# A change to a kernel

A Trainium2 kernel in raw Bass. Each change is traced through the code before it is run; then its result is given, and at the end why.

## The inputs

From the reference program:

~~~python
kernel_name = 'mk_macaron_d2_jaxref_r8_16f5ef'
~~~

The reference program's inputs, by name, type and shape:

~~~text
L0_attn_x: float32 [2, 2048, 128]
L0_attn_ln_w: float32 [128]
L0_attn_ln_b: float32 [128]
L0_attn_in_proj_w: float32 [772, 128]
L0_attn_conv_w: float32 [512, 4]
L0_attn_conv_b: float32 [512]
L0_attn_dt_bias: float32 [4]
L0_attn_A_log: float32 [4]
L0_attn_D: float32 [4]
L0_attn_norm_w: float32 [256]
L0_attn_out_proj_w: float32 [128, 256]
L0_ffn_weight: float32 [128, 128]
L0_ffn_gate_w: float32 [8, 128]
L0_ffn_lora_U: float32 [8, 16, 128]
L0_ffn_lora_V: float32 [8, 128, 16]
L1_attn_Wq: float32 [128, 128]
L1_attn_bq: float32 [128]
L1_attn_Wk: float32 [128, 128]
L1_attn_bk: float32 [128]
L1_attn_Wv: float32 [128, 128]
L1_attn_bv: float32 [128]
L1_attn_Wp: float32 [128, 128]
L1_attn_bp: float32 [128]
L1_ffn_gate_w: float32 [8, 128]
L1_ffn_experts_gate_up: float32 [8, 352, 128]
L1_ffn_experts_down: float32 [8, 128, 176]
L1_ffn_shared_gate_w: float32 [352, 128]
L1_ffn_shared_up_w: float32 [352, 128]
L1_ffn_shared_down_w: float32 [128, 352]
L1_ffn_shared_expert_gate_w: float32 [1, 128]
~~~

## The kernel

This version passes the check below. Parts that the changes do not touch are left out, as marked.

~~~python
from contextlib import ExitStack
from itertools import accumulate
import numpy as np
import concourse.bass as bass
import concourse.mybir as mybir
from concourse.alu_op_type import AluOpType as ALU
ACT = mybir.ActivationFunctionType
F32 = mybir.dt.float32
BF16 = mybir.dt.bfloat16
U32 = mybir.dt.uint32
I32 = mybir.dt.int32
AX = mybir.AxisListType
P = 128
BATCH, SEQ, DM = 2, 2048, 128
TILES_PER_BLOCK = 4
T4 = range(TILES_PER_BLOCK)
BT = TILES_PER_BLOCK * P
NBLK = BATCH * SEQ // BT
BLK_PER_BATCH = SEQ // BT
E0, RANK = 8, 16
UG = E0 * RANK + E0
HEADS, HDIM, DSTATE, DCONV = 4, 64, 128, 4
DINNER = HEADS * HDIM
XBC_CHUNKS = (DINNER + 2 * DSTATE) // P
CH_B, CH_C = DINNER // P, DINNER // P + 1
HALO = DCONV - 1
CHUNKS = 3
PRES, KEPT = 2, 6
FOLDED = [(2, 3), (2, 3)]
TAPPED = [tuple(c for c in range(XBC_CHUNKS) if c not in folded) for folded in FOLDED]
# ... lines 31 to 34 left out
SCH = 3
SCW = -(-ISHARED // (2 * SCH)) * 2
GATES = E1 + 1
ROUNDS = 2
SIZES = (4, 4, 4, 2, 2)
GROUPS = range(len(SIZES))
START = [0, *accumulate(SIZES)]
GROUP_OF = [g for g in GROUPS for _ in range(SIZES[g])]
NT = [n * TILES_PER_BLOCK for n in SIZES]
MAXT = [(TOPK * n * P + E1 * (P - 1)) // P for n in NT]
PAIRS = [-(-n // 2) for n in MAXT]
PAIR0 = [0, *accumulate(PAIRS)]
PAIR_OF = [(g, t) for g in GROUPS for t in range(PAIRS[g])]
MOST_NT, MOST_T = max(NT), max(MAXT)
SXS = 6
FOURS0 = [0, *accumulate(TOPK * n for n in SIZES)]
SENT = DM + 2
EMPTY_ROWS = 15
SPARE = EMPTY_ROWS * P + 2
EMPTY_LOADS = [-(-n // EMPTY_ROWS) for n in MAXT]
AHEADS, ADIM = 16, 8
QKV = 3 * DM
VW = QKV + 1
ND = DM + AHEADS
FFN0_W = (P, DM, UG, DM)
PROJ_W = (XBC_CHUNKS * P, DINNER + HEADS, XBC_CHUNKS * DCONV, XBC_CHUNKS, 1, 1)
SCAN_W = (HEADS, HEADS, HEADS, DINNER // P, DINNER // P * DM, P, P)
# ... lines 62 to 67 stand in the diff
CHUNK_AT = [29.3, 29.3, 29.3, 29.3, 29.3, 29.3, 29.3, 29.3]
GAP = 4.9
TAP_STEP = -4.07
FOLD_AT = 35.0
FINISH_AT = [12.7, 12.7, 12.7, 12.7, 12.7, 12.7, 12.7, 12.7]
AGAIN = [3.26, 3.26, 3.26, 3.26, -3.7, 3.26, 3.26, 3.26]
GATED_AT = [25.2, 25.2, 25.2, 25.2, 25.2, 25.2, 25.2, 25.2]
SORTED_AT = [7.0, 7.0, 7.0, 7.0, 7.0]
PAIR_AT = [23.9, 23.9, 23.9, 23.9, 23.9]
PACE = 3.27
COMBINED_AT = [19.3, 19.3, 4.3, 4.3, 4.3]
KV_AT = [104.8, 147.8, 197.8, 141.8, 147.8, 135.8, 147.8, 150.8]
SECOND_AT = [176.0, 209.0, 208.0, 281.0, 431.0, 426.0, 545.0, 515.0]
GATED_AGAIN_AT = [37.0, 37.0, 37.0, 37.0, 47.0, 47.0, 47.0, 47.0]
TAPPED_BY = [sum(len(TAPPED[k // BLK_PER_BATCH]) for k in range(b)) for b in range(NBLK + 1)]
FOLDED_BY = [XBC_CHUNKS * b - n for b, n in enumerate(TAPPED_BY)]
CHUNK = [[t + at + GAP * j for j in T4] for t, at in zip(MAMBA, CHUNK_AT)]
FINISH = [t[3] + at for t, at in zip(CHUNK, FINISH_AT)]
FFN0 = sorted([(FIRST[b], 0, b) for b in range(NBLK)] + [(FINISH[b] + AGAIN[b], 1, b) for b in range(NBLK)])
SECOND = [175.7 + t for t in SECOND_AT]
GATED = [t + at for t, at in zip(FINISH + SECOND, GATED_AT + GATED_AGAIN_AT)]
SORTED = [GATED[START[g + 1] - 1] + SORTED_AT[g] for g in GROUPS]
SEND_AT = [150.0, 150.0, 150.0, 150.0, 150.0]
PAIR = [[SORTED[g] + PAIR_AT[g] + PACE * k for k in range(PAIRS[g])] for g in GROUPS]
COMBINED = [PAIR[g][-1] + COMBINED_AT[g] + 10.0 * (i - START[g]) for i, g in enumerate(GROUP_OF)]
KV = [COMBINED[b] + KV_AT[b] for b in range(4)] + [max(COMBINED[b] + KV_AT[b], SECOND[b - 4] + 16.0) for b in range(4, NBLK)]
FFN0_AT = {(again, b): i for i, (_, again, b) in enumerate(FFN0)}
SEMAPHORES = """
# ... lines 96 to 102 stand in the diff
sx0 sx1 sx2 sx3 sx4 sx5 e_tr e_xT e_gu e_silu e_h e_trh e_hT e_down e_y sent0 sent1 sent2 sent3 added c_add store
k_var k_rstd k_shift k_xn k_turn k_xT k_qkv k_bias k_sub k_exp k_k k_q k_ctx k_ctxsum k_cm
o_turn o_qT o_bias o_num o_div o_addq o_turn2 o_oT o_proj o_res
dve pool place
""".split()
WINDOW, COOLS, WARMS = 3.413, 0.57, 0.9
FILLED = 0.8
FILLER = 0.222
LATENCY, PE_LATENCY, TRANSFER, TABLE = 0.12, 0.25, 2.2, 1.3
ROWS, UNDER_WAY = 1.6, 4
LOADED = 200.0
class Signals:
    def __init__(self, sems):
        self.sems, self.times, self.step, self.began, self.now = sems, {n: [] for n in sems}, {}, 0.0, 0.0
        self.late, self.since, self.filled = LATENCY, 0.0, 0
    def up(self, name, by=1, late=None):
        self.step[name] = by
        self.times[name].append(self.now + (late or (self.late if by == 1 else TRANSFER)))
        return self.sems[name], by
    def when(self, name, value):
        if value < 1:
            return 0.0
        times, nth = self.times[name], -(-value // self.step.get(name, 1))
        return times[nth - 1] if nth <= len(times) else None
class Clock:
    def __init__(self):
        self.window, self.busy, self.speed = 0, 0.0, 0.5
# ... lines 130 to 145 left out
        self.engine, self.signals, self.seen = engine, signals, {}
    def wait_ge(self, name, value):
        if value > self.seen.get(name, 0):
            self.seen[name] = value
            assert self.signals.when(name, value) is not None or name == "const", (name, value)
            self.engine.wait_ge(self.signals.sems[name], value)
class Bank:
    def __init__(self, tile):
        self.tile, self.freed = tile, ("const", 0)
class Two:
    def __init__(self, tile, banks):
        self.tile, self.banks = tile, banks
    def frees(self, name, value):
        for bank in self.banks:
# ... lines 160 to 162 left out
        self.psum, self.signals, self.held = psum, signals, {}
        self.banks = [Bank(psum[:, n, :]) for n in range(8)]
    def free(self, n, begin=0.0):
        freed = [self.signals.when(*k.freed) for k in self.banks]
# ... lines 167 to 175 left out
    def tile(self, *key):
        return self.held[key].tile
# ... lines 178 to 180 left out
        before = {}
# ... lines 182 to 211 left out
        self.piece, self.before, self.done = piece, before, -1
# ... lines 213 to 221 left out
        self.banks = [(1 if name == "bank" else 2, n) for name, n in needs if name in ("bank", "two")]
# ... lines 223 to 241 left out
def build(nc, d, out):
    with ExitStack() as ctx:
        def sb(name, shape, dt=F32):
            return ctx.enter_context(nc.sbuf_tensor(name, shape, dt))
        def ring(name, shape, n=2, dt=F32):
            return [sb(f"{name}{i}", shape, dt) for i in range(n)]
        def turned(tiles):
            return [t[:, :, :].rearrange("p j c -> p (j c)") for t in tiles]
        S = Signals({name: ctx.enter_context(nc.semaphore(name)) for name in SEMAPHORES})
# ... lines 251 to 260 left out
        ident, w0, ug0, v0 = views(w_ffn0, *FFN0_W)
# ... lines 262 to 265 left out
        dt_bias, a_log, d_skip, norm_w, out_w, tri_incl, tri_strict = views(w_scan, *SCAN_W)
        out_w = rows_of(out_w, DINNER // P)
        w_gates = sb("w_gates", [P, sum(GATES_W)])
        first_key, gate1, below, tile_start, slot_tile, place, spare, sg_w, su_w, sd_w = views(w_gates, *GATES_W)
        below, sd_w, place = rows_of(below, E1), rows_of(sd_w, SCH), rows_of(place, TOPK)
        w_attn = sb("w_attn", [P, sum(ATTN_W)])
        head_mask, qkv_w, qkv_b, p_w, p_b = views(w_attn, *ATTN_W)
        a_exp = sb("a_exp", [P, HEADS])
        gu_w = sb("gu_w", [P, E1 * 2 * IEXP])
        d_w = sb("d_w", [IHALF, E1 * 2 * DM])
        banks = Banks(ctx.enter_context(nc.psum_tensor("psum", [P, 8, 512], F32)), S)
        LNW = 4 * 6 + 4 * 2 + 4 + 4 + 4
        f0_ln = ring("f0_ln", [P, LNW])
        f0_xn = ring("f0_xn", [P, 4, DM])
        f0_xT = turned(f0_xn)
        f0_ex = ring("f0_ex", [P, 2, 2, E0])
        f0_gg = ring("f0_gg", [P, 2, 2, E0])
        f0_mx = ring("f0_mx", [P, 3, 2, 2])
        f0_tg = ring("f0_tg", [P, 4, DM])
        f0_tT = turned(f0_tg)
        m_ln = ring("m_ln", [P, LNW + 4 + 4 + 4 + 4])
        m_xh = ring("m_xh", [P, HALO + BT])
        m_xb = [t[:, HALO:].rearrange("p (j c) -> p j c", j=4) for t in m_xh]
        m_xT = [t[:, HALO:] for t in m_xh]
        m_halo = ring("m_halo", [P, XBC_CHUNKS, HALO])
        m_pre = ring("m_pre", [P, HALO + BT], PRES)
        m_cv = ring("m_cv", [P, XBC_CHUNKS, BT])
        m_g = ring("m_g", [P, 4, DINNER])
# ... lines 294 to 302 stand in the diff
        m_gT = [t[:, :, :].rearrange("p j c -> p (j c)").rearrange("p (c t) -> p c t", t=BT) for t in m_g]
        state = ring("state", [P, DINNER])
        state_q = sb("state_q", [P, DINNER])
        g_ln = ring("g_ln", [P, LNW])
        g_xn = ring("g_xn", [P, 4, SENT], KEPT)
        g_xT = ring("g_xT", [P, BT])
        g_g = ring("g_g", [P, 4, 4 * E1 + 4])
        g_s = ring("g_s", [P, 8, 4])
        s_sg = ring("s_sg", [P, SCH, BT])
        r_chosen = ring("r_chosen", [P, TOPK, MOST_NT * E1])
        r_score = ring("r_score", [P, MOST_NT])
        r_any = ring("r_any", [P, (MOST_NT + 1) * E1], dt=BF16)
        r_slot = ring("r_slot", [P, TOPK, MOST_NT], dt=U32)
        r_expert = ring("r_expert", [P, MOST_T], dt=I32)
        r_before = sb("r_before", [P, 2, (MOST_NT + 1) * E1], BF16)
        r_rank = sb("r_rank", [P, MOST_NT * E1])
        r_e = sb("r_e", [P, 4, E1])
        r_ee = sb("r_ee", [P, max(MOST_NT, E1, MOST_T) * E1])
        r_st = sb("r_st", [P, 3, max(TOPK * MOST_NT, MOST_T)])
        e_sx = ring("e_sx", [P, 2, SENT], SXS)
        e_xT = [t[:, :, 0:DM] for t in e_sx]
        e_h = ring("e_h", [P, 2 * 2 * P])
        e_hT = e_h
        e_y = ring("e_y", [P, 2, DM], 4)
        c_ys = sb("c_ys", [P, 2, TILES_PER_BLOCK, TOPK, DM])
        c_y = [c_ys[:, n, :, :, :] for n in range(2)]
        unused = c_ys[:, :, :, :, :].rearrange("p n j k c -> p (n j k c)")[:, 0:EMPTY_ROWS * SENT]
        k_ln = ring("k_ln", [P, LNW])
        k_xn = ring("k_xn", [P, 4, DM])
        k_xT = turned(k_xn)
        k_qkv = ring("k_qkv", [P, 4, VW])
        k_st = sb("k_st", [P, 3, 4 * 2 * AHEADS])
        a_q = ring("a_q", [P, 4, DM], BLK_PER_BATCH)
        a_ctx = ring("a_ctx", [P, DM + 1])
        a_cm = ring("a_cm", [P, DM + AHEADS])
        fold_w = {c: a_q[n] for n, c in enumerate(SCALED)}
        o_di = ring("o_di", [P, 2, 2, AHEADS])
# ... lines 340 to 344 left out
        carried = lambda k: k - -(-k // (SEQ // P))
# ... lines 346 to 348 left out
        def heads(ap, h=HEADS):
            return ap.rearrange("p (h c) -> p h c", h=h)
        def per_head(ap):
            return ap.unsqueeze(2).broadcast_to([P, HEADS, HDIM])
# ... lines 353 to 373 left out
        def kept(b):
            return list(enumerate(TAPPED[b // BLK_PER_BATCH], TAPPED_BY[b]))
        def left(b, n):
            return 0 if b % BLK_PER_BATCH == 0 else TAPPED_BY[b - 1] + n + 1
        def folded(b):
            return list(enumerate(FOLDED[b // BLK_PER_BATCH], FOLDED_BY[b]))
# ... lines 380 to 384 left out
        def tensor_program(e, on):
# ... lines 386 to 391 left out
            def transposes(bank, src, n=4, rows=P):
                for j in range(n):
                    last = e.transpose(bank.tile[0:rows, j * P:(j + 1) * P], src(j), ident[:, :])
# ... lines 395 to 436 left out
            def mamba(b):
                T, s, first = MAMBA[b], b % 2, b % BLK_PER_BATCH == 0
                xT, cv, dtt = m_xT[s], m_cv[s], m_dt[s]
                dt3 = dtt[:, :, :].rearrange("p k (j h) -> p k j h", h=HEADS)
# ... lines 441 to 447 left out
                for j in T4:
                    yield T + 9.5 + j * 0.6, 0.43, ("bank", 1), ("m_z", 4 * b + j), ("w_proj", 16), ("m_xT", b + 1), ("m_out", b - 1), ("m_gated", 4 * b - 4)
# ... lines 450 to 454 left out
                    e.matmul(bank.tile[:, 0:DINNER + HEADS], xT[:, j * P:(j + 1) * P], zdt_w[:, :],
                             start=True, stop=True).then_inc(*S.up("m_z"))
                    bank.freed = ("m_dtraw", 4 * b + j + 1)
                for n, (k, c) in enumerate(kept(b)):
                    yield T + 12.0 + TAP_STEP * n, 0.86, ("bank", 1), ("m_xbc", k), ("m_Y", 4 * b - 4), ("m_conv", k + 1 - PRES)
                    bank = banks.take(("m_xbc", k))
                    on.wait_ge(*bank.freed)
                    e.matmul(bank.tile[:, :], xbc_w[:, c * P:(c + 1) * P], xT[:, :],
                             start=True, stop=True).then_inc(*S.up("m_xbc"))
                    bank.freed = ("m_tap", k + 1)
                for n, (k, c) in enumerate(folded(b)):
                    yield T + FOLD_AT + 3.6 * n, 3.43, ("bank", 1), ("w_fold", len(SCALED)), ("m_fold", k), ("m_cvf", k - 1)
                    bank = banks.take(("m_fold", k))
                    on.wait_ge(*bank.freed)
                    keep_busy(bank)
                    on.wait_ge("w_fold", len(SCALED))
                    for tap in range(DCONV):
                        last = e.matmul(bank.tile[:, :], fold_w[c][:, tap, :], m_xh[s][:, tap:tap + BT],
                                        start=(tap == 0), stop=(tap == DCONV - 1))
                    last.then_inc(*S.up("m_fold"))
                    bank.freed = ("m_cvf", k + 1)
                yield T + 20.0, 0.66, ("bank", 1), ("m_y", 4 * b - 4), ("w_scan", 16), ("const", 3), ("m_dta", b + 1)
                bank = banks.take(("m_sums", b))
                on.wait_ge(*bank.freed)
                keep_busy(bank)
                on.wait_ge("w_scan", 16)
                on.wait_ge("const", 3)
                on.wait_ge("m_dta", b + 1)
                n = 4 * HEADS
                e.matmul(bank.tile[:, 0:n], tri_incl[:, :], dtt[:, 9, :], start=True, stop=True)
# ... lines 485 to 491 stand in the diff
                cv = m_cv[s]
# ... lines 493 to 500 stand in the diff
                on.wait_ge("m_cv", TAPPED_BY[b + 1] - (CH_C in TAPPED[b // BLK_PER_BATCH]))
                on.wait_ge("m_cvf", FOLDED_BY[b + 1] - (CH_C in FOLDED[b // BLK_PER_BATCH]))
                transposes(bank, lambda c: cv[:, c, tok], 3).then_inc(*S.up("m_tr"))
                bank.freed = ("m_xt", k + 1)
                bank = banks.take(("m_G", k))
                on.wait_ge(*bank.freed)
                on.wait_ge("m_cv", TAPPED_BY[b + 1])
                on.wait_ge("m_cvf", FOLDED_BY[b + 1])
                e.matmul(bank.tile[:, 0:P], cv[:, CH_B, tok], cv[:, CH_C, tok],
                         start=True, stop=True).then_inc(*S.up("m_G"))
# ... lines 511 to 519 stand in the diff
                on.wait_ge(*bank.freed)
                keep_busy(bank)
                on.wait_ge("m_xds", k + 1)
                e.matmul(bank.tile[:, 0:DINNER], ch[:, 2 * P:3 * P], ch[:, 6 * P:8 * P],
                         start=True, stop=True).then_inc(*S.up("m_S"))
                bank.freed = ("m_state", k + 1)
                yield (t + 4.5, 1.26, ("bank", 1), ("m_M", k + 1), ("m_xdt", k + 1),
                       ("m_state", 0 if first and j == 0 else k))
                bank = banks.take(("m_Y", k))
                on.wait_ge(*bank.freed)
                keep_busy(bank)
                if not (first and j == 0):
                    on.wait_ge("m_state", k)
                    e.matmul(bank.tile[:, DINNER:2 * DINNER], cv[:, CH_C, tok], state[(k + 1) % 2][:, :],
                             start=True, stop=True)
                on.wait_ge("m_M", k + 1)
                on.wait_ge("m_xdt", k + 1)
                for h in range(HEADS):
                    c = slice(h * HDIM, (h + 1) * HDIM)
                    last = e.matmul(bank.tile[:, c], m_et[k % 2][:, h, :],
                                    ch[:, 4 * P + h * HDIM:4 * P + (h + 1) * HDIM], start=True, stop=True)
                last.then_inc(*S.up("m_Y"))
                bank.freed = ("m_y", k + 1)
                yield None
            def finish(b):
                T, s = FINISH[b], b % 2
                for c in range(DINNER // P):
                    yield T + 0.5 * c, 0.43, ("bank", 1), ("m_gturn", 2 * b + c), ("m_gated", 4 * b + 4)
                    bank = banks.take(("m_gT", 2 * b + c))
                    on.wait_ge(*bank.freed)
                    keep_busy(bank)
                    on.wait_ge("m_gated", 4 * b + 4)
# ... lines 552 to 708 left out
            def attn_out(b):
# ... lines 710 to 717 left out
                bank.freed = ("o_qT", b + 1)
                yield T + 1.5, 0.96, ("two", 1), ("o_proj", b), ("o_qT", b + 1), ("k_cm", b // BLK_PER_BATCH + 1)
# ... lines 720 to 723 left out
                on.wait_ge("o_qT", b + 1)
                on.wait_ge("k_cm", b // BLK_PER_BATCH + 1)
                for j in T4:
                    last = e.matmul(two.banks[j // 2].tile[:, (j % 2) * ND:(j % 2 + 1) * ND], o_qT[:, j * P:(j + 1) * P],
# ... lines 728 to 736 left out
                bank.freed = ("o_oT", b + 1)
                yield T + 9.0, 0.88, ("bank", 1), ("o_oT", b + 1)
# ... lines 739 to 741 left out
                on.wait_ge("o_oT", b + 1)
                for j in T4:
                    last = e.matmul(bank.tile[:, j * P:(j + 1) * P], o_oT[:, j * P:(j + 1) * P], p_w[:, :],
# ... lines 745 to 753 left out
        def vector_program(e, on):
# ... lines 755 to 777 left out
            def ffn0(i):
# ... lines 779 to 794 left out
                wide = lambda ap: ap.unsqueeze(3).broadcast_to([P, 2, 2, E0])
# ... lines 796 to 808 left out
                for k in range(2):
                    last = e.tensor_tensor(f0_tg[s][:, 2 * k:2 * k + 2, :].rearrange("p j (e r) -> p j e r", r=RANK),
                                           ug[:, k, :, 0:E0 * RANK].rearrange("p j (e r) -> p j e r", r=RANK),
                                           gg[:, k, :, :].unsqueeze(3).broadcast_to([P, 2, E0, RANK]), ALU.mult)
# ... lines 813 to 818 left out
            def mamba(b):
                T, s, first, x = MAMBA[b], b % 2, b % BLK_PER_BATCH == 0, blk(b)
                dtt, cv, g, ex = m_dt[s], m_cv[s], m_g[s], m_ex[s]
                dt3 = dtt[:, :, :].rearrange("p k (j h) -> p k j h", h=HEADS)
                row = lambda k: dtt[:, k, :]
# ... lines 824 to 832 left out
                e.scalar_tensor_tensor(shifted, mv[:, :, 0].unsqueeze(1).broadcast_to([P, 2, 4]), -1.0, rstd, ALU.mult, ALU.mult)
                e.tensor_scalar(grown, rstd[:, 0, :], 1.0, None, ALU.add).then_inc(*S.up("m_shift"))
                for j in T4:
                    yield T + 11.0 + 0.6 * j, 0.16, ("m_dtraw", 4 * b + j), ("m_silu_z", 4 * b + j + 1), ("m_gated", 4 * b - 4), ("w_scan", 16)
                    on.wait_ge("w_scan", 16)
                    on.wait_ge("m_gated", 4 * b - 4)
                    on.wait_ge("m_silu_z", 4 * b + j + 1)
                    e.tensor_tensor(dt3[:, 0, j, :], banks.tile("m_z", 4 * b + j)[:, DINNER:DINNER + HEADS], dt_bias[:, :],
# ... lines 841 to 848 left out
                own(e.reciprocal(row(4), row(3)))
                settled()
                own(e.scalar_tensor_tensor(row(5), row(2), ATANH[7], row(4), ALU.mult, ALU.mult))
                settled()
                own(e.scalar_tensor_tensor(row(6), row(5), 1.0 / ATANH[7] ** 2, row(5), ALU.mult, ALU.mult))
                settled()
                own(e.scalar_tensor_tensor(row(7), row(6), ATANH[6] / ATANH[7], row(6), ALU.add, ALU.mult))
                settled()
                for k in (5, 4, 3, 2, 1):
                    own(e.scalar_tensor_tensor(row(7), row(7), ATANH[k] / ATANH[7], row(6), ALU.add, ALU.mult))
                    settled()
                own(e.scalar_tensor_tensor(row(7), row(7), ATANH[0] / ATANH[7], row(5), ALU.add, ALU.mult))
                settled()
                own(e.scalar_tensor_tensor(row(8), row(0), 0.0, row(7), ALU.max, ALU.add))
                settled()
                on.wait_ge("a_exp", 1)
                e.scalar_tensor_tensor(dt3[:, 9, :, :], dt3[:, 8, :, :], -1.0, a_exp[:, :].unsqueeze(1).broadcast_to([P, 4, HEADS]),
                                       ALU.mult, ALU.mult).then_inc(*S.up("m_dta"))
                for n, (k, c) in enumerate(kept(b)):
                    yield T + 15.0 + TAP_STEP * n, 2.5, ("m_conv", k), ("m_tap", k + 1), ("m_halo_in", k + 1)
                    pre = m_pre[k % PRES]
                    on.wait_ge("m_tap", k + 1)
                    on.wait_ge("m_halo_in", k + 1)
                    for tap in range(HALO):
                        v = e.scalar_tensor_tensor(cv[:, c, :], pre[:, tap:tap + BT], conv_w[:, c, tap:tap + 1], cv[:, c, :],
                                                   ALU.mult, ALU.add)
                        if tap < HALO - 1:
# ... lines 876 to 881 stand in the diff
                yield None
            def chunk(b, j):
                first, ex = b % BLK_PER_BATCH == 0, m_ex[b % 2]
                t, k = CHUNK[b][j], 4 * b + j
                hj = slice(j * HEADS, (j + 1) * HEADS)
                ch, et = m_ch[k % CHUNKS], m_et[k % 2]
                xt, gm, x_d = ch[:, 0:3 * P], ch[:, 3 * P:4 * P], ch[:, 8 * P:10 * P]
                old, new = state[(k + 1) % 2], state[k % 2]
                yield t + 1.0, 0.28, ("m_G", k + 1)
                on.wait_ge("m_G", k + 1)
                e.tensor_tensor(gm, banks.tile("m_G", k)[:, 0:P], tri_incl[:, :], ALU.mult).then_inc(*S.up("m_gm"))
# ... lines 893 to 900 stand in the diff
                if first and j == 0:
                    on.wait_ge("m_stateq", carried(k))
                    e.tensor_copy(new[:, :], banks.tile("m_S", k)[:, 0:DINNER]).then_inc(*S.up("m_state"))
                else:
                    on.wait_ge("m_stateq", carried(k + 1))
                    e.tensor_tensor(new[:, :], state_q[:, :], banks.tile("m_S", k)[:, 0:DINNER],
                                    ALU.add).then_inc(*S.up("m_state"))
                yield t + 6.0, 1.27, ("m_Y", k + 1), ("m_dx", k + 1)
                ybank = banks.tile("m_Y", k)
                on.wait_ge("m_Y", k + 1)
                on.wait_ge("m_dx", k + 1)
                v = e.tensor_tensor(x_d, ybank[:, 0:DINNER], x_d, ALU.add)
                if not (first and j == 0):
                    own(v)
                    own(e.tensor_tensor(heads(xt[:, 0:DINNER]), heads(ybank[:, DINNER:2 * DINNER]),
                                        per_head(ex[:, 0, hj]), ALU.mult))
                    settled()
                    v = e.tensor_tensor(x_d, x_d, xt[:, 0:DINNER], ALU.add)
                v.then_inc(*S.up("m_y"))
                yield None
            def finish(b):
                T, s, x = FINISH[b], b % 2, blk(b)
                yield T + 5.0, 1.15, ("m_out", b + 1), ("m_rrms", b + 1), ("m_sum", b + 1)
                on.wait_ge("m_out", b + 1)
                on.wait_ge("m_rrms", b + 1)
                on.wait_ge("m_sum", b + 1)
                for j in T4:
# ... lines 928 to 931 left out
            def gates(i):
# ... lines 933 to 952 left out
                wide = lambda ap: ap.unsqueeze(2).broadcast_to([P, 4, E1])
                keys = first_key[:, :].unsqueeze(1).broadcast_to([P, 4, E1])
# ... lines 955 to 969 left out
                own(e.scalar_tensor_tensor(rest, chosen[0], -3.0e38, below, ALU.mult, ALU.add))
# ... lines 971 to 1008 left out
            def sort(g):
# ... lines 1010 to 1012 left out
                last_of = lambda ap, n: ap.unsqueeze(2).broadcast_to([P, ap.shape[1], n])
                among = lambda ap, n: ap.unsqueeze(1).broadcast_to([P, n, ap.shape[1]])
# ... lines 1015 to 1097 left out
            def attn_kv(b):
# ... lines 1099 to 1119 left out
                wide = lambda ap: ap.unsqueeze(3).broadcast_to([P, 4, ap.shape[2], ADIM])
# ... lines 1121 to 1125 left out
                yield (T + 14.0, 3.6, ("k_exp", b + 1), ("o_addq", b - BLK_PER_BATCH + 1),
                       ("o_turn", b - BLK_PER_BATCH + 1), ("m_fold", FOLDED_BY[NBLK]))
# ... lines 1128 to 1136 left out
                on.wait_ge("m_fold", FOLDED_BY[NBLK])
# ... lines 1138 to 1147 left out
                if nth == BLK_PER_BATCH - 1:
                    on.wait_ge("k_ctxsum", b + 1)
                    own(e.tensor_tensor(cm[:, 0:DM].rearrange("p (h c) -> p h c", c=ADIM),
                                        ctx_t[:, 0:DM].rearrange("p (h c) -> p h c", c=ADIM),
                                        head_mask[:, :].unsqueeze(2).broadcast_to([P, AHEADS, ADIM]), ALU.mult))
# ... lines 1153 to 1155 left out
            def attn_out(b):
# ... lines 1157 to 1164 left out
                on.wait_ge("m_Y", 4 * NBLK)
                for k in range(2):
                    last = e.tensor_tensor(o[:, 2 * k:2 * k + 2, :].rearrange("p j (h c) -> p j h c", c=ADIM),
                                           nd[:, k, :, 0:DM].rearrange("p j (h c) -> p j h c", c=ADIM),
                                           di[:, k, :, :].unsqueeze(3).broadcast_to([P, 2, AHEADS, ADIM]), ALU.mult)
# ... lines 1170 to 1183 left out
        def scalar_program(e, on):
            def normalise(dst, src, t, done):
                _, _, _, rstd, shifted = ln_parts(t)
                for j in T4:
                    last = e.activation(dst[:, j, :], src[:, j, :], ACT.Identity, scale=rstd[:, j:j + 1],
                                        bias=shifted[:, j:j + 1])
# ... lines 1190 to 1192 left out
            def ffn0(i):
# ... lines 1194 to 1202 left out
                yield T + 7.2, 0.23, "exp", ("f0_sub", i + 1)
                on.wait_ge("f0_sub", i + 1)
                ex = f0_ex[s][:, :, :, :]
                e.activation(ex, ex, ACT.Exp).then_inc(*S.up("f0_exp"))
# ... lines 1207 to 1210 left out
            def mamba(b):
                T, s, x = MAMBA[b], b % 2, blk(b)
                dtt, cv, g, ex = m_dt[s], m_cv[s], m_g[s], m_ex[s]
                _, _, rstd, shifted, _ = m_ln_parts(m_ln[s])
                yield T + 3.0, 1.65, ("m_shift", b + 1), ("m_xbc", TAPPED_BY[max(b - 1, 0)]), ("m_fold", FOLDED_BY[max(b - 1, 0)])
                on.wait_ge("m_shift", b + 1)
                on.wait_ge("m_xbc", TAPPED_BY[max(b - 1, 0)])
                on.wait_ge("m_fold", FOLDED_BY[max(b - 1, 0)])
                for j in T4:
                    last = e.activation(m_xb[s][:, j, :], x[:, j, :], ACT.Identity, scale=rstd[:, 1, j:j + 1],
                                        bias=shifted[:, 1, j:j + 1])
                last.then_inc(*S.up("m_xn"))
                yield (T + 8.7, 1.0, ("w_proj", 16), ("m_turn", b + 1), ("m_out", b - 1), ("const", 3), ("m_fold", FOLDED_BY[b]))
                on.wait_ge("w_proj", 16)
                on.wait_ge("m_turn", b + 1)
                on.wait_ge("m_fold", FOLDED_BY[b])
                if FOLDED[b // BLK_PER_BATCH] and b % BLK_PER_BATCH == 0:
                    on.wait_ge("const", 3)
                    e.activation(m_xh[s][:, 0:HALO], ones[:, 0:HALO], ACT.Copy, scale=0.0)
                if FOLDED[b // BLK_PER_BATCH] and b % BLK_PER_BATCH < BLK_PER_BATCH - 1:
                    e.activation(m_xh[1 - s][:, 0:HALO], banks.tile("m_x", b)[:, BT - HALO:], ACT.Identity, scale=ln_w[:, 0:1],
                                 bias=ln_b[:, 0:1])
                e.activation(m_xT[s][:, :], banks.tile("m_x", b)[:, :], ACT.Identity, scale=ln_w[:, 0:1],
                             bias=ln_b[:, 0:1]).then_inc(*S.up("m_xT"))
                for j in T4:
                    yield T + 10.2 + 0.6 * j, 0.38, "silu", ("m_silu_z", 4 * b + j), ("m_z", 4 * b + j + 1), ("m_out", b - 1)
                    on.wait_ge("m_out", b - 1)
                    on.wait_ge("m_z", 4 * b + j + 1)
                    e.activation(g[:, j, :], banks.tile("m_z", 4 * b + j)[:, 0:DINNER], ACT.Silu).then_inc(*S.up("m_silu_z"))
                for n, (k, c) in enumerate(kept(b)):
                    pre = m_pre[k % PRES]
                    yield (T + 12.5 + TAP_STEP * n, 1.3, ("m_tap", k), ("m_xbc", k + 1), ("m_conv", k + 1 - PRES), ("m_halo_out", k + 1 - PRES),
                           ("m_Y", 4 * b - 4))
                    bank = banks.tile("m_xbc", k)
                    on.wait_ge("m_xbc", k + 1)
                    on.wait_ge("m_conv", k + 1 - PRES)
                    on.wait_ge("m_halo_out", k + 1 - PRES)
                    e.activation(pre[:, HALO:HALO + BT], bank[:, :], ACT.Copy)
                    on.wait_ge("m_Y", 4 * b - 4)
                    e.activation(cv[:, c, :], bank[:, :], ACT.Identity, scale=conv_w[:, c, HALO:HALO + 1],
                                 bias=conv_b[:, c:c + 1]).then_inc(*S.up("m_tap"))
                yield T + 23.2, 0.21, "exp", ("m_sums", b + 1), ("m_y", 4 * b - 4), ("m_stateq", carried(4 * b - 4))
                on.wait_ge("m_sums", b + 1)
                on.wait_ge("m_y", 4 * b - 4)
                on.wait_ge("m_stateq", carried(4 * b - 4))
                e.activation(ex[:, :, :], banks.tile("m_sums", b)[:, 0:12 * HEADS].rearrange("p (k n) -> p k n", k=3),
                             ACT.Exp).then_inc(*S.up("m_exps"))
                yield None
            def residual(b):
                x = blk(b)
                _, _, _, shifted, grown = m_ln_parts(m_ln[b % 2])
                yield MAMBA[b] + 25.0, 1.65, ("m_xn", b + 1)
                on.wait_ge("m_xn", b + 1)
                for j in T4:
                    last = e.activation(x[:, j, :], x[:, j, :], ACT.Identity, scale=grown[:, j:j + 1],
                                        bias=shifted[:, 0, j:j + 1])
                last.then_inc(*S.up("m_sum"))
                yield None
            def softplus(b):
                dtt = m_dt[b % 2]
                yield MAMBA[b] + 13.6, 0.21, "exp", ("m_neg", b + 1)
                on.wait_ge("m_neg", b + 1)
                e.activation(dtt[:, 2, :], dtt[:, 1, :], ACT.Exp).then_inc(*S.up("m_spexp"))
                yield None
            def folds(b, k, c):
                cv = m_cv[b % 2]
                yield MAMBA[b] + 17.0, 0.7, "silu", ("m_fold", k + 1), ("m_Y", 4 * b - 4)
                on.wait_ge("m_fold", k + 1)
                on.wait_ge("m_Y", 4 * b - 4)
                e.activation(cv[:, c, :], banks.tile("m_fold", k)[:, :], ACT.Silu, bias=conv_b[:, c:c + 1]).then_inc(*S.up("m_cvf"))
                yield None
            def conv(b, n, k, c):
                cv = m_cv[b % 2]
                yield MAMBA[b] + (17.5 + TAP_STEP * n if n < 3 else 23.0), 0.63, "silu", ("m_conv", k + 1)
                on.wait_ge("m_conv", k + 1)
                e.activation(cv[:, c, :], cv[:, c, :], ACT.Silu).then_inc(*S.up("m_cv"))
                yield None
# ... lines 1288 to 1300 stand in the diff
                on.wait_ge("m_res", b - 1)
                on.wait_ge("m_sq", k)
                e.activation(m_sq[:, :], g[:, j, :], ACT.Square, accum_out=m_rs[s][:, 0, j:j + 1]).then_inc(*S.up("m_sq"))
                yield None
            def finish(b):
                T, s = FINISH[b], b % 2
                for c in range(DINNER // P):
                    k = 2 * b + c
                    yield T + 0.8 + 0.5 * c, 0.69, ("m_gT", k), ("m_gturn", 2 * b + 2), ("m_sq", 4 * b + 4)
                    on.wait_ge("m_gturn", 2 * b + 2)
                    on.wait_ge("m_sq", 4 * b + 4)
                    e.activation(m_gT[s][:, c, :], banks.tile("m_gT", k)[:, :], ACT.Copy,
                                 scale=norm_w[:, c:c + 1]).then_inc(*S.up("m_gT"))
                yield None
            def gates(i):
                T, s, b = GATED[i], i % 2, i % NBLK
                yield T + 3.0, 1.65, ("g_shift", i + 1), *given_out(i)
                for signal in given_out(i):
                    on.wait_ge(*signal)
                on.wait_ge("g_shift", i + 1)
                normalise(g_xn[i % KEPT][:, :, 0:DM], blk(b), g_ln[s], "g_xn")
                yield T + 4.7, 0.6, ("g_turn", i + 1), ("s_up", SCH * (i - 1))
                on.wait_ge("g_turn", i + 1)
                on.wait_ge("s_up", SCH * (i - 1))
                copy(g_xT[s][:, :], banks.tile("g_x", i)[:, :], "g_xT")
                yield T + 7.2, 0.29, "exp", ("g_sub", i + 1), ("s_res", i - 1)
                logits = banks.tile("g_logits", i)[:, 0:4 * GATES].rearrange("p (j e) -> p j e", e=GATES)
                on.wait_ge("g_sub", i + 1)
                on.wait_ge("s_res", i - 1)
                e.activation(g_s[s][:, 6, :], logits[:, :, E1], ACT.Exp, scale=-1.0).then_inc(*S.up("g_sgexp"))
                e.activation(g_g[s][:, 0, :], g_g[s][:, 0, :], ACT.Exp).then_inc(*S.up("g_exp"))
# ... lines 1332 to 1338 left out
            def experts(g, t):
# ... lines 1340 to 1355 left out
                for j in range(m):
                    last = e.activation(e_y[k % 4][:, j, :], banks.tile("e_y", k)[:, j * P:(j + 1) * P], ACT.Copy,
                                        scale=e_sx[k % SXS][:, j, DM + 1:DM + 2])
                last.then_inc(*S.up("e_y"))
                yield None
            def attn_kv(b):
# ... lines 1362 to 1369 left out
                yield T + 13.0, 1.06, "exp", ("k_sub", b + 1)
                qk = k_qkv[s][:, :, 0:2 * DM]
                on.wait_ge("k_sub", b + 1)
                e.activation(qk, qk, ACT.Exp).then_inc(*S.up("k_exp"))
                yield None
            def attn_out(b):
# ... lines 1376 to 1379 left out
                on.wait_ge("m_Y", 4 * NBLK)
                copy(o_qT[:, :], banks.tile("o_q", b)[:, :], "o_qT")
                yield T + 8.2, 0.6, ("o_turn2", b + 1)
                on.wait_ge("o_turn2", b + 1)
                copy(o_oT[:, :], banks.tile("o_o", b)[:, :], "o_oT")
                yield None
            def decays():
                yield MAMBA[0] + 3.5, 0.1, "exp", ("w_scan", 16)
                on.wait_ge("w_scan", 16)
                e.activation(a_exp[:, :], a_log[:, :], ACT.Exp).then_inc(*S.up("a_exp"))
# ... lines 1390 to 1400 left out
        def gpsimd_program(e, on):
# ... lines 1402 to 1410 left out
            def mamba(b):
                T, s, first, x = MAMBA[b], b % 2, b % BLK_PER_BATCH == 0, blk(b)
                dtt, ex, g, rs = m_dt[s], m_ex[s], m_g[s], m_rs[s]
                _, veps, rstd, _, _ = m_ln_parts(m_ln[s])
                yield T + 2.0, 1.64, ("m_var", b + 1)
                on.wait_ge("m_var", b + 1)
                on.wait_ge("const", 1)
                e.tensor_tensor(rstd, veps, neghalf[:, :].unsqueeze(1).broadcast_to([P, 2, 4]), ALU.pow).then_inc(*S.up("m_rstd"))
                for n, (k, c) in enumerate(kept(b)):
                    pre = m_pre[k % PRES]
                    yield T + 11.5 + TAP_STEP * n, 0.19, ("m_halo_in", k), ("m_conv", k + 1 - PRES), ("m_halo_out", k + 1 - PRES), ("m_halo_out", left(b, n))
                    on.wait_ge("m_conv", k + 1 - PRES)
                    on.wait_ge("m_halo_out", k + 1 - PRES)
                    on.wait_ge("m_halo_out", left(b, n))
                    if first:
                        e.memset(pre[:, 0:HALO], 0.0).then_inc(*S.up("m_halo_in"))
                    else:
                        e.tensor_copy(pre[:, 0:HALO], m_halo[(b + 1) % 2][:, c, :]).then_inc(*S.up("m_halo_in"))
                yield None
            def halo(b, n, k, c):
                yield MAMBA[b] + 14.5 + TAP_STEP * n, 0.19, ("m_tap", k + 1), ("m_halo_in", k + 1)
                on.wait_ge("m_tap", k + 1)
                on.wait_ge("m_halo_in", k + 1)
                e.tensor_copy(m_halo[b % 2][:, c, :], m_pre[k % PRES][:, BT:BT + HALO]).then_inc(*S.up("m_halo_out"))
                yield None
            def chunk(b, j):
                first = b % BLK_PER_BATCH == 0
                dtt, ex, g = m_dt[b % 2], m_ex[b % 2], m_g[b % 2]
                t, k = CHUNK[b][j], 4 * b + j
                hj = slice(j * HEADS, (j + 1) * HEADS)
# ... lines 1441 to 1451 stand in the diff
                e.tensor_tensor(heads(x_dt), xh, per_head(dtt[:, 8, hj]), ALU.mult).then_inc(*S.up("m_xdt"))
                on.wait_ge("m_dtr", b + 1)
                e.tensor_tensor(heads(x_dtr), xh, per_head(dtt[:, 10, hj]), ALU.mult).then_inc(*S.up("m_xds"))
                e.tensor_tensor(heads(x_d), xh, per_head(d_skip[:, :]), ALU.mult).then_inc(*S.up("m_dx"))
                if not (first and j == 0):
                    yield t + 4.2, 0.57, ("m_state", k), ("m_exps", b + 1)
                    on.wait_ge("m_state", k)
                    on.wait_ge("m_exps", b + 1)
                    e.tensor_tensor(heads(state_q[:, :]), heads(state[(k + 1) % 2][:, :]), per_head(ex[:, 2, hj]),
                                    ALU.mult).then_inc(*S.up("m_stateq"))
                yield t + 9.0, 0.69, ("m_y", k + 1), ("m_silu_z", k + 1)
                on.wait_ge("m_y", k + 1)
                on.wait_ge("m_silu_z", k + 1)
                e.tensor_tensor(g[:, j, :], ch[:, 8 * P:10 * P], g[:, j, :], ALU.mult).then_inc(*S.up("m_gated"))
                yield None
            def finish(b):
                T, rs = FINISH[b], m_rs[b % 2]
                yield T + 0.5, 1.29, ("m_sq", 4 * b + 4), ("m_res", b - 1)
                on.wait_ge("m_sq", 4 * b + 4)
                on.wait_ge("m_res", b - 1)
                e.tensor_scalar(rs[:, 1, :], rs[:, 0, :], 1.0 / DINNER, EPS, ALU.mult, ALU.add).then_inc(*S.up("pool"))
                on.wait_ge("pool", b + 1)
                e.tensor_tensor(rs[:, 2, :], rs[:, 1, :], neghalf[:, :], ALU.pow).then_inc(*S.up("m_rrms"))
                yield None
            def gates(i):
                yield GATED[i] + 2.0, 1.02, ("g_var", i + 1)
                on.wait_ge("g_var", i + 1)
# ... lines 1479 to 1524 left out
            def attn_out(b):
# ... lines 1526 to 1529 left out
                e.tensor_tensor(x, x, p_b[:, :].unsqueeze(1).broadcast_to([P, 4, DM]), ALU.add).then_inc(*S.up("o_bias"))
# ... lines 1531 to 1549 left out
            def tri_cast():
                yield MAMBA[0] + 1.0, 0.55, ("w_scan", 16)
                on.wait_ge("w_scan", 16)
                e.tensor_copy(tri_b[:, :], tri_incl[:, :]).then_inc(*S.up("const"))
                yield None
            def taps():
                for c in SCALED:
                    yield MAMBA[0] + 2.0, 1.15, ("w_proj", 16), ("w_taps", 16 * len(SCALED))
                    on.wait_ge("w_proj", 16)
                    on.wait_ge("w_taps", 16 * len(SCALED))
                    e.tensor_tensor(fold_w[c][:, :, :], fold_w[c][:, :, :],
                                    xbc_w[:, c * P:(c + 1) * P].unsqueeze(1).broadcast_to([P, DCONV, P]),
                                    ALU.mult).then_inc(*S.up("w_fold"))
# ... lines 1563 to 1569 left out
        def sync_program(e, on):
# ... lines 1571 to 1583 left out
            for n, c in enumerate(SCALED):
                issued(256)
                e.dma_start(fold_w[c][:, :, :], d["taps"][:, n, :, :]).then_inc(*S.up("w_taps", 16))
# ... lines 1587 to 1644 left out
def every_row(a):
    return np.broadcast_to(np.asarray(a, np.float32).reshape(1, -1), (P, np.size(a)))
# ... lines 1647 to 1699 left out
~~~

## The check

Each version is built for the chip and then run in the instruction-level simulator with its race detector on. The run must end, and the outputs must be finite and agree with the reference within bounds. A version can fail by a data race, a semaphore race, a deadlock, NaN or inf, wrong values, a read of memory that it has not written, or a refusal by the build. The simulator fills memory that was never written with NaN and refuses most reads of bytes that still belong to an earlier tile.

## Change 1, to the kernel above

~~~diff
--- before.py
+++ after.py
@@ -62,6 +62,7 @@
 GATES_W = (E1, GATES, E1 * E1, MOST_NT, MOST_T, TOPK * MOST_NT, EMPTY_ROWS, SCH * SCW, SCH * SCW, SCH * DM)
 ATTN_W = (AHEADS, QKV, QKV, DM, DM)
 EPS = 1e-5
+LARGEST = 3.0e38
 ATANH = [2.0 / (2 * k + 1) for k in range(8)]
 FIRST = [-6.0, 20.1, 58.2, 69.3, 100.4, 125.5, 150.6, 175.7]
 MAMBA = [16.3, 41.4, 66.5, 91.6, 116.7, 141.8, 166.9, 192.0]
@@ -96,7 +97,7 @@
 in0 in1 in2 in3 x4 w_ffn0 w_proj w_scan w_gates w_late const a_exp
 f0_var f0_rstd f0_shift f0_xn f0_turn f0_xT f0_ug f0_sub f0_exp f0_tg f0_tgT f0_tT f0_out f0_res
 m_var m_rstd m_shift m_xn m_sum m_turn m_xT m_z m_silu_z m_dtraw m_neg m_spexp m_dta m_sums m_exps m_dtr
-w_taps w_fold m_fold m_cvf m_xbc m_tap m_halo_in m_halo_out m_conv m_cv m_seg m_tr m_G m_xt m_gm m_D m_decay m_xdt m_xds m_dx m_M m_S m_Y
+w_taps w_fold m_fold m_cvf m_xbc m_tap m_halo_in m_halo_out m_conv m_cv m_run m_tr m_G m_xt m_gm m_D m_decay m_xdt m_xds m_dx m_M m_S m_Y
 m_state m_stateq m_y m_gated m_sq m_rrms m_gturn m_gT m_out m_res
 g_var g_rstd g_shift g_xn g_turn g_xT g_logits g_sub g_sgexp g_exp g_any g_weight g_score s_gate s_up s_silu s_h s_down s_res
 r_before r_rank r_free r_slot r_expert empty zeros scatter0 scatter1
@@ -294,9 +295,9 @@
         m_dt = ring("m_dt", [P, 11, 4 * HEADS])
         m_ex = ring("m_ex", [P, 3, 4 * HEADS])
         m_rs = ring("m_rs", [P, 3, 4])
-        m_seg = ring("m_seg", [P, HEADS, P])
-        m_et = m_seg
-        o_qT, o_oT = (t[:, :, :].rearrange("p h t -> p (h t)") for t in m_seg)
+        m_et = ring("m_et", [P, HEADS, P])
+        m_run = ring("m_run", [P, 4 * HEADS])
+        o_qT, o_oT = (t[:, :, :].rearrange("p h t -> p (h t)") for t in m_et)
         o_o = o_oT.rearrange("p (j c) -> p j c", c=DM)
         m_ch = ring("m_ch", [P, 10 * P], CHUNKS)
         m_sq = sb("m_sq", [P, DINNER])
@@ -485,7 +486,7 @@
                 e.matmul(bank.tile[:, n:2 * n], tri_strict[:, :], dtt[:, 9, :], start=True, stop=True)
                 e.matmul(bank.tile[:, 2 * n:3 * n], ones[:, :], dtt[:, 9, :],
                          start=True, stop=True).then_inc(*S.up("m_sums"))
-                bank.freed = ("m_exps", b + 1)
+                bank.freed = ("m_dtr", b + 1)
                 yield None
             def chunk(b, j):
                 s, first = b % 2, b % BLK_PER_BATCH == 0
@@ -493,8 +494,8 @@
                 t, k = CHUNK[b][j], 4 * b + j
                 tok = slice(j * P, (j + 1) * P)
                 ch = m_ch[k % CHUNKS]
-                yield (t, 1.4, ("bank", 3), ("m_gated", k + 1 - CHUNKS), ("m_cv", TAPPED_BY[b + 1]), ("m_cvf", FOLDED_BY[b + 1]),
-                       ("m_seg", k + 1))
+                yield (t, 0.98, ("bank", 3), ("m_gated", k + 1 - CHUNKS), ("m_cv", TAPPED_BY[b + 1]), ("m_cvf", FOLDED_BY[b + 1]),
+                       ("m_run", b + 1))
                 bank = banks.take(("m_tr", k))
                 on.wait_ge(*bank.freed)
                 keep_busy(bank)
@@ -511,9 +512,10 @@
                 bank.freed = ("m_gm", k + 1)
                 bank = banks.take(("m_D", k))
                 on.wait_ge(*bank.freed)
-                on.wait_ge("m_seg", k + 1)
-                e.matmul(bank.tile[:, :], tri_strict[:, :], m_seg[k % 2][:, :, :].rearrange("p h t -> p (h t)"),
-                         start=True, stop=True).then_inc(*S.up("m_D"))
+                on.wait_ge("m_run", b + 1)
+                for h in range(HEADS):
+                    last = e.transpose(bank.tile[:, h * P:(h + 1) * P], m_run[s][:, j * HEADS + h:j * HEADS + h + 1].broadcast_to([P, P]), ident[:, :])
+                last.then_inc(*S.up("m_D"))
                 bank.freed = ("m_decay", k + 1)
                 yield t + 4.0, 0.43, ("bank", 1), ("m_xds", k + 1)
                 bank = banks.take(("m_S", k))
@@ -876,6 +878,10 @@
                             own(v)
                             settled()
                     v.then_inc(*S.up("m_conv"))
+                yield T + 22.9, 0.2, ("m_sums", b + 1), ("m_Y", 4 * b - 4)
+                on.wait_ge("m_sums", b + 1)
+                on.wait_ge("m_Y", 4 * b - 4)
+                e.tensor_scalar(m_run[s][:, :], banks.tile("m_sums", b)[:, 0:4 * HEADS], -1.0, None, ALU.mult).then_inc(*S.up("m_run"))
                 yield T + 23.6, 0.23, ("m_exps", b + 1)
                 on.wait_ge("m_exps", b + 1)
                 e.tensor_tensor(row(10), row(8), ex[:, 1, :], ALU.mult).then_inc(*S.up("m_dtr"))
@@ -893,8 +899,8 @@
                 yield t + 2.5, 0.82, ("m_decay", k + 1), ("m_gm", k + 1)
                 on.wait_ge("m_decay", k + 1)
                 on.wait_ge("m_gm", k + 1)
-                e.tensor_tensor(et[:, :, :], et[:, :, :], gm.unsqueeze(1).broadcast_to([P, HEADS, P]),
-                                ALU.mult).then_inc(*S.up("m_M"))
+                e.scalar_tensor_tensor(et[:, :, :], et[:, :, :], LARGEST, gm.unsqueeze(1).broadcast_to([P, HEADS, P]),
+                                       ALU.min, ALU.mult).then_inc(*S.up("m_M"))
                 yield t + 5.0, 0.42, ("m_S", k + 1), ("m_Y", k), ("m_stateq", carried(k + 1))
                 on.wait_ge("m_S", k + 1)
                 on.wait_ge("m_Y", k)
@@ -1288,13 +1294,16 @@
             def chunk(b, j):
                 s, g = b % 2, m_g[b % 2]
                 t, k = CHUNK[b][j], 4 * b + j
-                yield t + 1.0, 1.1, "exp", ("m_tr", k + 1), ("m_gated", k + 1 - CHUNKS), ("m_D", k + 1)
+                yield t + 1.0, 1.55, "exp", ("m_tr", k + 1), ("m_gated", k + 1 - CHUNKS), ("m_D", k + 1), ("m_Y", k - 1)
                 on.wait_ge("m_tr", k + 1)
                 on.wait_ge("m_gated", k + 1 - CHUNKS)
                 copy(m_ch[k % CHUNKS][:, 0:3 * P], banks.tile("m_tr", k)[:, 0:3 * P], "m_xt")
                 on.wait_ge("m_D", k + 1)
-                e.activation(m_et[k % 2][:, :, :], banks.tile("m_D", k)[:, :].rearrange("p (h t) -> p h t", h=HEADS),
-                             ACT.Exp).then_inc(*S.up("m_decay"))
+                on.wait_ge("m_Y", k - 1)
+                for h in range(HEADS):
+                    last = e.activation(m_et[k % 2][:, h, :], banks.tile("m_D", k)[:, h * P:(h + 1) * P], ACT.Exp, scale=-1.0,
+                                        bias=m_run[s][:, j * HEADS + h:j * HEADS + h + 1])
+                last.then_inc(*S.up("m_decay"))
                 yield t + 10.0, 0.4, ("m_gated", k + 1), ("m_rrms", b - 1), ("m_res", b - 1), ("m_sq", k)
                 on.wait_ge("m_gated", k + 1)
                 on.wait_ge("m_rrms", b - 1)
@@ -1441,11 +1450,6 @@
                 ch = m_ch[k % CHUNKS]
                 xh = heads(ch[:, 0:DINNER])
                 x_dt, x_dtr, x_d = (ch[:, (4 + 2 * n) * P:(6 + 2 * n) * P] for n in range(3))
-                yield t - 1.2, 1.0, ("m_dta", b + 1), ("m_Y", k - 1)
-                on.wait_ge("m_dta", b + 1)
-                on.wait_ge("m_Y", k - 1)
-                e.tensor_tensor(m_seg[k % 2][:, :, :], tri_incl[:, :].unsqueeze(1).broadcast_to([P, HEADS, P]),
-                                dtt[:, 9, hj].unsqueeze(2).broadcast_to([P, HEADS, P]), ALU.mult).then_inc(*S.up("m_seg"))
                 yield t + 1.5, 1.73, ("m_xt", k + 1), ("m_gated", k + 1 - CHUNKS), ("m_dtr", b + 1)
                 on.wait_ge("m_xt", k + 1)
                 on.wait_ge("m_gated", k + 1 - CHUNKS)
~~~

### Trace

1. The hunks, in the diff's order.
- `LARGEST = 3.0e38`: a new constant.
- `SEMAPHORES`: `m_seg` is renamed `m_run`.
- Buffers: `m_et` becomes its own ring `[P, 4, 128]`; `m_run` is a new ring `[P, 16]` of 2 slots; `o_qT`, `o_oT` view `m_et`.
- TensorE `mamba`: bank `m_sums` is freed at `("m_dtr", b + 1)`, not `m_exps`.
- TensorE `chunk`: the yield names `("m_run", b + 1)`; bank `m_D` is written by 4 transposes of a broadcast column of `m_run[s]`.
- VectorE `mamba`: a new `tensor_scalar` reads bank `m_sums` columns 0:16 and writes `m_run[s]`.
- VectorE `chunk`: `et = min(et, LARGEST) * gm`.
- ScalarE `chunk`: a new wait `("m_Y", k - 1)`; 4 `Exp` activations with `scale=-1.0` and bias from `m_run[s]`.
- GpSimd `chunk`: the `m_seg` product goes, with its waits on `m_dta` and `m_Y`.

2. Space. `m_et` replaces `m_seg` byte for byte; `m_run` adds 2 × 16 × 4 = 128 bytes per partition. The total cannot be formed from the printed lines, and the growth is small.

3. Old arithmetic. Row 9 is `-1.0 * dt * a_exp`, so a[p] ≤ 0. `m_seg[p, h, t] = tri_incl[p, t] * a[p]`, and the matmul gave D[m, t] = Σp tri_strict[p, m] · tri_incl[p, t] · a[p]. `ex[:, 0]` scales the carried state at token m, so the `tri_incl` sum is cum[m], the sum over p ≤ m; `tri_strict` feeds `m_dtr`, the sum over p > m. D is cum[t] − cum[m] for t > m and 0 elsewhere: never positive, so `Exp` lay in [0, 1].

4. New arithmetic. `m_run[p, c] = -cum[p, c]`. The transpose input is in[p, t] = run[p], so the bank holds D[m, t] = run[t]. The activation computes exp(−run[t] + run[m]) = exp(cum[t] − cum[m]). For t ≥ m this is the old value. Column `j * HEADS + h` matches the layout `"p k (j h)"`: k = 0 uses columns 0 to 3 of slot 0, k = 13 (b = 3, j = 1) columns 4 to 7 of slot 1, k = 31 columns 12 to 15 of slot 1. The kept triangle is right.

5. Does the masked triangle overflow? For t < m the argument is |a[t+1]| + … + |a[m]|, positive, over up to 127 tokens. Float32 overflows above about 88.7, a mean dt · a_exp of 0.7 per token. The values of `a_log` and `dt_bias` are not printed. `LARGEST` and `ALU.min` exist to clamp an inf: min(inf, 3e38) · 0 = 0 in `et`, so the outputs stay clean. The inf itself is still written into `m_et` by ScalarE before the clamp. This is possible and depends on the data.

6. The new reader of bank `m_sums`. The producer is TensorE: `.then_inc(*S.up("m_sums"))` after the third matmul, reaching b + 1. Two consumers now follow it.
- VectorE: `on.wait_ge("m_sums", b + 1)`, `on.wait_ge("m_Y", 4 * b - 4)`, then the read of `banks.tile("m_sums", b)[:, 0:4 * HEADS]` on all 128 partitions.
- ScalarE: `on.wait_ge("m_sums", b + 1)`, `("m_y", 4 * b - 4)`, `("m_stateq", carried(4 * b - 4))`, then `Exp` of `banks.tile("m_sums", b)[:, 0:12 * HEADS]`, also on 128 partitions.

7. Does anything order these two reads? For b = 0: VectorE waits `m_sums` ≥ 1 and `m_Y` ≥ −4; ScalarE waits `m_sums` ≥ 1, `m_y` ≥ −4 and `carried(-4)` = −4 − 0 = −4. `wait_ge` emits nothing unless `value > self.seen.get(name, 0)`, so both engines are released by the single increment of `m_sums`. ScalarE's read has no wait on `m_run`; VectorE's read has no wait on `m_exps`, which it awaits only one step later, for `m_dtr`. For b = 3 the other waits are `m_Y` ≥ 8, `m_y` ≥ 8, `m_stateq` ≥ 7; for b = 7 they are 24, 24 and 22. All come from chunks of block b − 2, and none ties one read to the other. The printed waits on `m_run` stand on TensorE only, in `chunk`, planned at T + 29.3, after both reads at T + 22.9 and T + 23.2.

8. Is read against read a fault? The Trainium skill, "PSUM — Partial Sum Buffer", states that two engines on one bank and quadrant at once raise a collision error, ScalarE read with VectorE read included, whether the columns are the same or disjoint, and that colliding readers mostly get wrong data. The passing code orders such a pair: the VectorE read of bank `m_z` waits `on.wait_ge("m_silu_z", 4 * b + j + 1)` behind ScalarE's `Silu`. The `m_sums` pair shares one bank, all four quadrants and columns 0:16 with no such line. This is an unordered bank conflict in every block, first at b = 0.

9. Freeing bank `m_sums`. `m_dtr` b + 1 is raised by a VectorE instruction that waits `m_exps` b + 1, so ScalarE's read is complete. The `m_run` instruction stands before it on VectorE, whose queue the same PSUM page calls strict FIFO. The next TensorE write into the bank therefore follows both reads, and this hunk holds.

10. Reuse of `m_run[s]`. Block b overwrites the slot of block b − 2, last read in chunk k = 4b − 5. The wait `m_Y` ≥ 4b − 4 covers it: `m_Y` k + 1 waits `m_M` k + 1, which waits `m_decay` k + 1, raised on the last `Exp`, which waited `m_D` k + 1 from the last transpose. For b = 2, `m_Y` ≥ 4 covers k = 3; for b = 7, 24 covers k = 23. The first reads: TensorE waits `m_run` b + 1, and ScalarE's bias read follows through `m_D` k + 1. All 16 columns are written before any read.

11. Waits removed with the GpSimd block. `("m_Y", k - 1)` guarded the rewrite of slot k % 2; ScalarE, now the first writer, carries it: k = 2 waits `m_Y` ≥ 1, k = 31 waits 30. `("m_dta", b + 1)` guarded the read of row 9. GpSimd still reads `dtt[:, 8, hj]` for `m_xdt`; the waits printed just before it are `m_xt` and `m_gated`, with `m_dtr` awaited only after it. `m_xt` k + 1 follows `m_tr`, which waits `m_cv`, which waits `m_conv`, a VectorE instruction placed after `m_dta` in `mamba`, and row 8 was `settled()` before `m_dta`. The chain through `m_conv` orders that read. `o_qT` and `o_oT` keep `on.wait_ge("m_Y", 4 * NBLK)`.

12. Operands. The transposes write fp32 `[128, 128]` blocks into columns 0:512 of one bank, and none accumulates. Their input has a step-0 free dimension; whether a transpose accepts that, the Trainium skill does not say. `min` with an fp32 immediate, an SBUF `[P, 1]` bias and one PSUM input to `tensor_scalar` are all legal. Counts agree: `m_D` and `m_decay` still rise once per chunk, `m_run` once per block, and no wait points forward in a cycle.

13. Weighing. The unordered pair of steps 7 and 8 is present on every schedule and is reached at block 0, before any chunk runs, so it comes ahead of the possible inf of step 5, which the clamp removes from the outputs. A refusal of the broadcast transpose would come earlier but has no support in the printed lines. The forecast is a PSUM bank conflict between VectorE and ScalarE on bank `m_sums`.

Verdict before the run: it fails with a data race (chance of passing: 24 in 100).

### Result

The version failed with a data race.

~~~text
PsumBankConflict: PSUM bank conflict (core 0): Activation READ(psum) and the earlier DVE READ(psum) both use PSUM bank 2, partitions 0-31, and nothing orders them: the earlier instruction is DVE instruction #120 and engine Activation is only synchronized with DVE instructions through #119.
Prior Instruction I-623 : DVE TensorScalarPtr wait:S[m_sums]>=1 out=[dt.float32@m_run0_set:[[16, 128], [1, 16]]] in=[dt.float32@psum_set+1024:[[4096, 128], [1, 16]], -1] op0=AluOpType.mult reverse0=False op1=AluOpType.bypass reverse1=False apply_transpose=False is_tensor_scalar_addr=False is_scalar_tensor_tensor=False is_tensor_tensor_scan=False negate_second_output=False  update:S[m_run]++1
Current Instruction I-674 : ACT Activation wait:S[m_sums]>=1 out=[dt.float32@m_ex0_set:[[48, 128], [1, 48]]] in=[dt.float32@psum_set+1024:[[4096, 128], [1, 48]], 0, 1, 0] func=ActivationFunctionType.Exp  update:S[m_exps]++1
~~~

## Trying a fix

Steps 6 to 8 found this: DVE #120, the `m_run` product, and the Activation `Exp` into `m_ex0` both read bank 2 on `S[m_sums]>=1`, and Activation is synchronized only through #119. A repair can make one reader wait for the other; `Exp` behind `m_run` keeps the planned order.

~~~diff
--- before.py
+++ after.py
@@ -1256,6 +1256,7 @@
                     e.activation(cv[:, c, :], bank[:, :], ACT.Identity, scale=conv_w[:, c, HALO:HALO + 1],
                                  bias=conv_b[:, c:c + 1]).then_inc(*S.up("m_tap"))
-                yield T + 23.2, 0.21, "exp", ("m_sums", b + 1), ("m_y", 4 * b - 4), ("m_stateq", carried(4 * b - 4))
+                yield T + 23.2, 0.21, "exp", ("m_sums", b + 1), ("m_run", b + 1), ("m_y", 4 * b - 4), ("m_stateq", carried(4 * b - 4))
                 on.wait_ge("m_sums", b + 1)
+                on.wait_ge("m_run", b + 1)
                 on.wait_ge("m_y", 4 * b - 4)
                 on.wait_ge("m_stateq", carried(4 * b - 4))
~~~

`m_run` reaches b + 1 only when VectorE has read the bank, so `Exp` follows in every block. No cycle appears: the `m_run` instruction needs `m_sums` and older `m_Y`, its earlier taps need `m_tap`, and ScalarE raises that before `Exp`; `m_dtr` comes later. Space is unchanged. What remains is the overflow in the masked triangle, clamped before it is multiplied by zero, and the altered placement of pieces. Both look smaller than the fault removed. Chance of passing: 84 in 100.

The patched version produced NaN or inf.

~~~text
NonfiniteError: dt.float32@psum_set+384:[[4096, 128], [1, 128]]_acted has 127 nonfinite elements, 0.775146484375%
~~~

### A second try, on top of the first

The run shows the bank conflict gone and a second fault that it hid, the one step 5 held possible. The message names an activation of psum_set+384, `[[4096, 128], [1, 128]]`: bank 0, columns 384 to 511, which fits head 3 of `m_D`; it names no chunk. 127 of 16384 elements, 0.775 percent, are nonfinite. The change's `Exp` with `scale=-1.0` and bias `m_run` computes exp(cum[t] - cum[m]); below the diagonal that argument is positive and overflows before `LARGEST` acts. The old masked matmul left 0 there. A repair must bound the argument before `Exp`. With `m_run` holding +cum, `Relu` of cum[m] - cum[t] is exact where t ≥ m and 0 elsewhere; `Exp` of its negative stays within 1. In-place `Exp` needs a wait on `Relu`.

~~~diff
--- before.py
+++ after.py
@@ -98,5 +98,5 @@
 f0_var f0_rstd f0_shift f0_xn f0_turn f0_xT f0_ug f0_sub f0_exp f0_tg f0_tgT f0_tT f0_out f0_res
 m_var m_rstd m_shift m_xn m_sum m_turn m_xT m_z m_silu_z m_dtraw m_neg m_spexp m_dta m_sums m_exps m_dtr
-w_taps w_fold m_fold m_cvf m_xbc m_tap m_halo_in m_halo_out m_conv m_cv m_run m_tr m_G m_xt m_gm m_D m_decay m_xdt m_xds m_dx m_M m_S m_Y
+w_taps w_fold m_fold m_cvf m_xbc m_tap m_halo_in m_halo_out m_conv m_cv m_run m_tr m_G m_xt m_gm m_D m_fall m_decay m_xdt m_xds m_dx m_M m_S m_Y
 m_state m_stateq m_y m_gated m_sq m_rrms m_gturn m_gT m_out m_res
 g_var g_rstd g_shift g_xn g_turn g_xT g_logits g_sub g_sgexp g_exp g_any g_weight g_score s_gate s_up s_silu s_h s_down s_res
@@ -882,5 +882,5 @@
                 on.wait_ge("m_sums", b + 1)
                 on.wait_ge("m_Y", 4 * b - 4)
-                e.tensor_scalar(m_run[s][:, :], banks.tile("m_sums", b)[:, 0:4 * HEADS], -1.0, None, ALU.mult).then_inc(*S.up("m_run"))
+                e.tensor_scalar(m_run[s][:, :], banks.tile("m_sums", b)[:, 0:4 * HEADS], 1.0, None, ALU.mult).then_inc(*S.up("m_run"))
                 yield T + 23.6, 0.23, ("m_exps", b + 1)
                 on.wait_ge("m_exps", b + 1)
@@ -1303,7 +1303,9 @@
                 on.wait_ge("m_Y", k - 1)
                 for h in range(HEADS):
-                    last = e.activation(m_et[k % 2][:, h, :], banks.tile("m_D", k)[:, h * P:(h + 1) * P], ACT.Exp, scale=-1.0,
+                    last = e.activation(m_et[k % 2][:, h, :], banks.tile("m_D", k)[:, h * P:(h + 1) * P], ACT.Relu, scale=-1.0,
                                         bias=m_run[s][:, j * HEADS + h:j * HEADS + h + 1])
-                last.then_inc(*S.up("m_decay"))
+                last.then_inc(*S.up("m_fall"))
+                on.wait_ge("m_fall", k + 1)
+                e.activation(m_et[k % 2][:, :, :], m_et[k % 2][:, :, :], ACT.Exp, scale=-1.0).then_inc(*S.up("m_decay"))
                 yield t + 10.0, 0.4, ("m_gated", k + 1), ("m_rrms", b - 1), ("m_res", b - 1), ("m_sq", k)
                 on.wait_ge("m_gated", k + 1)
~~~

Every argument of `Exp` is now at most 0, so its result lies in [0, 1], and the mask still multiplies the lower triangle by 0. `m_fall` rises once per chunk, in the same piece and before its wait, so it closes no cycle. It adds one semaphore and no memory. The risks are the semaphore total, the first use of `Relu` among the printed lines, and a third fault still hidden; none looks likely. Chance of passing: 85 in 100.

The patched version passed the check.

The runs confirm that the `m_run` wait removed the bank conflict and that bounding the argument removed the overflow; the patched version was not run on a chip. Both patches cure. Given up are the overlap of the two bank reads and the single pass of `Exp` straight from PSUM. `LARGEST` with `ALU.min` now clamps nothing and could go; so could ScalarE's wait on `m_sums`, which `m_run` implies.

## Why change 1 failed

The first rule comes from the Trainium skill, "PSUM — Partial Sum Buffer": two engines may not use one bank and quadrant unordered, read against read included. Before the change ScalarE was the only printed reader of bank `m_sums`, so no pair existed.

The second rule is the check's: an activation's result must be finite where it is produced, so a later `min` and a mask of zeros come too late. Before the change the mask entered ahead of `Exp`, through `m_seg`, and kept every argument at or below 0.

A chip would be harmed by the first fault whenever the two reads overlap: the same skill page states that a collision raises an error and that colliding readers mostly get wrong data.

The trace in hindsight. Steps 7 and 8 decided the first result: block 0's waits reduce to `m_sums` ≥ 1 on both engines.

Step 5 decided the second. It held the overflow possible and left it to data that is not printed; the first try's run showed it. Steps 5 and 13 weighed it by the outputs, which the clamp would keep clean, while the check stopped at the nonfinite result of `Exp` itself.

Step 12's doubt is settled for the build and the simulator: the broadcast transposes were accepted, and the patched version passed with them. No run shows them on a chip. Step 2's total could not be formed; the build found room. Step 3 inferred the triangle orientation from use, the host data being left out. Step 11's chain `m_xt` after `m_tr` rested partly on the left-out `copy`.

To carry over. When a change adds a second engine as reader of a PSUM bank, check that, wherever they share a quadrant, one reader waits for the other to complete, directly or through a chain of waits; a shared wait on the producing matmul does not order them. Then check that the bank's release signal follows the last reader. When a mask moves from before an exponential to after it, and the argument can overflow where the mask is zero, bound the argument first: a later clamp can keep the outputs clean, but under this check it comes after the inf has been found.
